# A change to a kernel

A Trainium2 kernel in raw Bass. Each change is traced through the code before it is run; then its result is given, and at the end why.

## The inputs

From the reference program:

~~~python
kernel_name = 'mk_seq_postln_d2_jaxref_r4_341c7e'
~~~

The reference program's inputs, by name, type and shape:

~~~text
L0_attn_x: float32 [4, 512, 512]
L0_attn_qk_w: float32 [512, 512]
L0_attn_vg_w: float32 [1024, 512]
L0_attn_o_w: float32 [512, 512]
L0_attn_a_w: float32 [16, 512]
L0_attn_b_w: float32 [16, 512]
L0_attn_b_bias: float32 [16]
L0_attn_beta_bias: float32 [16]
L0_attn_A_log: float32 [16]
L0_attn_dt_bias: float32 [16]
L0_attn_q_conv_w: float32 [256, 1, 4]
L0_attn_k_conv_w: float32 [256, 1, 4]
L0_attn_v_conv_w: float32 [512, 1, 4]
L0_ffn_gate_weight: float32 [8, 512]
L0_ffn_gate_up_weights: float32 [8, 704, 512]
L0_ffn_down_weights: float32 [8, 512, 352]
L0_ffn_shared_gate_up: float32 [1408, 512]
L0_ffn_shared_down: float32 [512, 704]
L1_attn_in_proj_w: float32 [2048, 512]
L1_attn_conv_w: float32 [1024, 4]
L1_attn_conv_b: float32 [1024]
L1_attn_x_proj_w: float32 [160, 1024]
L1_attn_dt_proj_w: float32 [1024, 128]
L1_attn_dt_proj_b: float32 [1024]
L1_attn_A_log: float32 [1024, 16]
L1_attn_D: float32 [1024]
L1_attn_out_proj_w: float32 [512, 1024]
L1_ffn_W_up: float32 [2048, 512]
L1_ffn_W_gate: float32 [2048, 512]
L1_ffn_W_down: float32 [512, 2048]
~~~

## The kernel

This version passes the check below. Parts that the changes do not touch are left out, as marked.

~~~python
from contextlib import ExitStack
import numpy as np
import concourse.bass as bass
from concourse import mybir
F32 = mybir.dt.float32
F32R = mybir.dt.float32r
BF16 = mybir.dt.bfloat16
U32 = mybir.dt.uint32
ALU = mybir.AluOpType
ACT = mybir.ActivationFunctionType
AX_X = mybir.AxisListType.X
ds = bass.ds
P = 128
B, T, D = 4, 512, 512
KT = D // P
NTOK = B * T
H, DK, DV = 16, 16, 32
CH = 16
NCH = T // CH
HG = 2
# ... lines 21 to 24 left out
E, FE = 8, 352
# ... lines 26 to 28 left out
SC = NC0 - EC
# ... lines 30 to 39 left out
EPS_LN = 1e-5
# ... lines 41 to 44 left out
    def __init__(self, eng, sem, base=0):
        self.eng, self.sem, self.base, self.n = eng, sem, base, 0
    def link(self, ins):
        self.n += 1
        ins.then_inc(self.sem, 1)
        self.eng.wait_ge(self.sem, self.base + self.n)
def build(nc, a, out):
    ctx = ExitStack()
    with ctx:
# ... lines 54 to 57 left out
        def scratch(name, shape):
            return nc.dram_tensor(name, shape, F32).ap()
        nr = [0]
        def rview(at, size, pat=None, **kw):
# ... lines 62 to 66 left out
        xh = [rview(at, 2048, "p (k t) -> p k t", k=KT) for at in (21248, 32000, 25856, 16896)]
# ... lines 68 to 90 left out
        def view(at, size, pat=None, **kw):
            v = ar[:, at:at + size]
            return v.rearrange(pat, **kw) if pat else v
# ... lines 94 to 98 left out
        O = view(12288, 8192, "p (g h t) -> p g h t", g=HG, h=8)
# ... lines 100 to 136 left out
        S = tA[:, 0:512].rearrange("p (s l v) -> p s l v", s=2, l=TL)
# ... lines 138 to 149 left out
        ident = const(P)
        selk = const(2 * 32).rearrange("p (c h) -> p c h", c=2)
        selkT = const(2 * P).rearrange("p (c m) -> p c m", c=2)
        bones = const(P)
# ... lines 154 to 165 left out
        epsc = sb("epsc", [P, 4])
        onesd = sb("onesd", [P, P])
# ... lines 168 to 171 left out
        negA = sb("negA", [H, 1])
        bb = sb("bb", [48, 1])
        wab2 = sb("wab2", [P, KT, 48])
        psum = ctx.enter_context(nc.psum_tensor("psum", [P, 8, 512], F32))
        g_scr = scratch("g_scr", (B, P, 4 * T))
        v_tok = scratch("v_tok", (B, T, H * DV))
# ... lines 178 to 184 stand in the diff
        names = """consts xload wload conv_mm first_ok conv_ok qs_ok g_mm g_free g_out vt_out ab_mm gt_mm gt_a gt_d
        gt_row sq_ok nrm_mm std_ok rinv_ok bc_mm bc_used ab_used dch ach pch ini kx_ok g1_mm g_ev m_out
        m_in t_out t_in v_in pt_ok kx2_ok qx_ok tx_ok ax_ok k_out kc_mm kc_ok ks_mm r_ok tr_mm vn_ok st_mm
        s_ok o_mm o_ok osq_ok ostd_ok og_ok ms_mm kst_ok kst_mm xl_in on2 orv y_mm x_ok zr_out rl_out mk_ok sc_out gt_in0 gt_in1 ln_mean ln_c
        ln_c2 ln_sq ln_var ln_std ln_done out_done lg_mm rt_d rt_a f_du f_g f_u
        f_s f_act xw_in cw_used c_mm c_first c_ok c_sil xp_mm xd_ok bc_out dt_mm dt_ok
        sp_a sp_d sp_f du_ok out_mm res_ok da_ok db_ok sc hc_ok hp_ok red_mm ys_ok dg_ok z_mm z_ok f_gh f_gs
        f_dh f_ds f_hh f_hl xh_ok xl_ok th_ok tl_ok ab_ok sum_mm sc_ok tq_ok t_g t_u t_s
# ... lines 193 to 196 left out
        base = {}
        def renew(new, old, at):
            s[new], base[new] = s[old], at
        def wait(eng, name, n):
            eng.wait_ge(s[name], base.get(name, 0) + n)
        for new, old, at in (
# ... lines 203 to 205 left out
                ("xt_mm", "conv_mm", NQKV * B), ("xt_ok", "first_ok", NQKV * B), ("rk_mm", "gt_mm", B + 2 * NCH), ("sl_ok", "gt_row", B + 2 * NCH),
                ("rk_ini", "sq_ok", B + NCH), ("sh_mm", "nrm_mm", B + 2 * NCH), ("sx_ok", "std_ok", B + 2 * NCH), ("wh_ok", "rinv_ok", B + 2 * NCH),
                ("wl_ok", "bc_mm", 4 * B + 2 * NCH), ("bx_mm", "g_mm", 8 * B), ("bxh_ok", "ab_mm", 2 * B), ("bxl_ok", "gt_a", 2 * B),
                ("bg_mm", "gt_d", 2 * B), ("bu_mm", "qs_ok", NQKV * B), ("bs_ok", "kx_ok", 16 * B), ("ba_ok", "kx2_ok", NCH),
# ... lines 210 to 215 stand in the diff
            renew(new, old, at)
        ring = [("r", 0, 0)]
# ... lines 218 to 226 left out
        def ring_wait(pe, *tile):
# ... lines 228 to 235 left out
            elif kind == "r":
                pe.wait_ge(s["gt_a"], 2 * b + 1)
            elif kind == "k":
                pe.wait_ge(s["kc_ok"], 2 * b + i + 1)
            else:
                pe.wait_ge(s["g_free"], 2 + 8 * b + (4 if kind == "v" else 0) + i + 1)
        lnsq = tmpA[:]
        lnstd = dec[:, 0:2].rearrange("p a t -> p (a t)")
        lnrs = dec[:, 2:4].rearrange("p a t -> p (a t)")
# ... lines 245 to 251 stand in the diff
        hs = [view(at, 512) for at in (36096, 36608, 43008, 43520)]
        ha = [view(at, 512) for at in (37120, 25344, 44032, 44544)]
        XT = view(8192, 8192, "p (t c) -> p t c", t=NTOK // P)
# ... lines 255 to 257 left out
        hsil = tA[:, 768:768 + 2 * FE].rearrange("p (u f) -> p u f", u=2)
        ob = view(40448, 2048, "p (u r c) -> p u r c", u=2, r=2)
# ... lines 260 to 270 stand in the diff
        wtop = view(46464, 32, "p (i t) -> p i t", i=2)
        tri = view(46496, 128)
        rmask = view(46624, 128, "p (e t) -> p e t", e=E)
        tot = view(46752, 128)
        cum = view(46880, 128, "p (e t) -> p e t", e=E)
        jota = view(47008, NBLK)
        c_of, nb_of, cb_of, st_of, ones8 = (view(47032 + E * i, E) for i in range(5))
# ... lines 278 to 297 left out
        ts = view(10240, 1024, "p (s t) -> p s t", s=2)
        tu = view(11264, 1024, "p (s t) -> p s t", s=2)
# ... lines 300 to 323 stand in the diff
        def square_act(act, q):
            act.wait_ge(s["ln_c"], q + 1)
            nc.scalar.activation(lnsq, x[:, :, (q % B) * T:(q % B + 1) * T], ACT.Square).then_inc(s["ln_sq"], 1)
        def root_act(act, q):
            act.wait_ge(s["ln_var"], q + 1)
            nc.scalar.activation(lnstd, psum[:, 7], ACT.Sqrt, bias=epsc[:, 1:2]).then_inc(s["ln_std"], 1)
        def ln_dve(dve, q):
            center_dve(dve, q)
            scale_dve(dve, q)
        def center_dve(dve, q):
            v = nc.vector
            xb = x[:, :, (q % B) * T:(q % B + 1) * T]
            dve.wait_ge(s["ln_mean"], q + 1)
            v.tensor_tensor(xb, xb, psum[:, 7].unsqueeze(1).broadcast_to([P, KT, T]), ALU.subtract).then_inc(s["ln_c"], 1)
        def scale_dve(dve, q):
            root_inverse_dve(dve, q)
            apply_scale_dve(dve, q)
        def root_inverse_dve(dve, q):
            dve.wait_ge(s["ln_std"], q + 1)
            nc.vector.reciprocal(lnrs, lnstd).then_inc(s["ln_c2"], 1)
        def apply_scale_dve(dve, q):
            xb = x[:, :, (q % B) * T:(q % B + 1) * T]
            dve.wait_ge(s["ln_c2"], q + 1)
            nc.vector.tensor_tensor(xb, xb, lnrs.unsqueeze(1).broadcast_to([P, KT, T]), ALU.mult).then_inc(s["ln_done"], 1)
# ... lines 348 to 350 left out
        def mean_pe(pe, q):
            mm = nc.tensor.matmul
            pe.wait_ge(s["x_ok"], q + 1)
            xb = x[:, :, (q % B) * T:(q % B + 1) * T]
# ... lines 355 to 357 left out
        def var_pe(pe, q):
            mm = nc.tensor.matmul
            pe.wait_ge(s["ln_sq"], q + 1)
            for k in range(KT):
                ins = mm(psum[:, 7], onesd[:], lnsq[:, k], start=(k == 0), stop=(k == KT - 1))
            ins.then_inc(s["ln_var"], 1)
# ... lines 364 to 379 left out
        def moe_sync(sp):
# ... lines 381 to 400 left out
            def tokens(k):
                u = k % 2
                if k >= 2:
                    wait(sp, "bx_mm", 2 * (k - 1))
                sp.dma_start(xr[:, u], x_scr[BLK * k:BLK * k + BLK].rearrange("(r p) c -> p r c", p=P)).then_inc(s[f"xr_in{u}"], 16)
            def store(k):
                wait(sp, "bo_ok", 2 * k + 2)
                sp.dma_start(o_scr[BLK * k:BLK * k + BLK].rearrange("(r p) c -> p r c", p=P), ob[:, k % 2]).then_inc(s[f"oo_out{k % 2}"], 16)
# ... lines 409 to 431 left out
        OUT_BANK = 7
# ... lines 433 to 437 left out
        LAST_BANK = (2, 3, 0, 1)
# ... lines 439 to 451 left out
        RING = 6
        bc_in = [(s["bc_in0"], 0), (s["bc_in1"], 0)] + [(s[f"f_gin{u}"], 16 * B * SC // 4) for u in range(4)]
        def wait_bc(eng, k):
            landed, base = bc_in[k % RING]
# ... lines 456 to 528 left out
        def route_consts_pool(pool):
            g = nc.gpsimd
            g.iota(tri, [[1, P]], base=0, channel_multiplier=-1, allow_small_or_imprecise_dtypes=True).then_inc(s["rk_ini"], 1)
            wait(pool, "rk_ini", 1)
            g.tensor_scalar(tri, tri, 0.0, None, ALU.is_gt).then_inc(s["rk_ini"], 1)
            g.memset(rmask, 1.0).then_inc(s["rk_ini"], 1)
            wait(pool, "rk_ini", 3)
            g.memset(rmask[:, :, 0:1], 0.0).then_inc(s["rk_ini"], 1)
            g.memset(ones8, 1.0).then_inc(s["rk_ini"], 1)
            g.iota(jota, [[1, NBLK]], base=0, channel_multiplier=0, allow_small_or_imprecise_dtypes=True).then_inc(s["rk_ini"], 1)
        def moe_pool(pool):
# ... lines 540 to 556 left out
            def add_rows(b):
                for t in range(4):
                    i = 4 * b + t
                    wait(pool, "cm_a", 2 * i + 2)
                    nc.gpsimd.tensor_tensor(ytk[:, t], ytk[:, t], G[b][:, t, 1], ALU.add).then_inc(s["cm_ok"], 1)
# ... lines 562 to 593 left out
        def ternary_pool(pool):
            pool.sem_inc(s["t_act"], 2)
            with pool.Fori(0, B * NC1 // 2) as h:
                for u in range(2):
                    n = 2 * h + u
                    pool.wait_ge(s["t_s"], n + 2)
# ... lines 600 to 608 stand in the diff
                act.wait_ge(s["f_g"], n + 1)
                if n >= 2:
                    act.wait_ge(s["f_act"], n - 1)
# ... lines 612 to 617 left out
            def round_x(b):
                if b == 2:
                    wait(act, "bd_mm", 2 * (NBLK - 1))
                if b == 3:
                    wait(act, "wl_ok", 4 * NBLK)
                cp(xh[b], x[:, :, b * T:(b + 1) * T]).then_inc(s["xh_ok"], 1)
# ... lines 624 to 657 left out
            def scale_rows(i):
                b, t = divmod(i, 4)
                act.wait_ge(s[f"gt_in{b % 2}"], 128 * (b // 2 + 1))
                if i >= 4:
# ... lines 662 to 669 stand in the diff
                    if t < NT:
                        tile_out(t)
# ... lines 672 to 674 left out
                if n == 2:
                    round_x(1)
                for j in {NA - 3: (0,), NA - 2: (1,), NA - 1: (2, 3)}.get(n, ()):
# ... lines 678 to 708 left out
        def scan_act(act):
# ... lines 710 to 714 left out
            def first_tap(b, c):
# ... lines 716 to 720 left out
                nc.scalar.activation(cacc[:, c % 2], psum[:, 4 + c % 2], ACT.Identity, scale=mamc[:, c, 3:4],
                                     bias=mamc[:, c, 4:5]).then_inc(s["c_first"], 1)
# ... lines 723 to 771 left out
            def decay(b, i, t):
# ... lines 773 to 775 left out
                if k % 2 == 0:
                    bank = 6
                    if k or t:
                        act.wait_ge(s["sc"], 4 + (2 * k + 1 if t else 2 * (k - 2) + 2))
                else:
                    bank = 2 + t
# ... lines 782 to 877 left out
        def ternary_act(act):
# ... lines 879 to 891 left out
            def round_x(b, i):
                k = slice(2 * i, 2 * i + 2)
                nc.scalar.copy(txh[:, k], x[:, k, b * T:(b + 1) * T]).then_inc(s["xh_ok"], 1)
            act.wait_ge(s["z_ok"], NDT * B)
            act.wait_ge(s["ln_done"], 2 * B + 1)
            round_x(0, 0)
            round_x(0, 1)
            for b in range(B):
# ... lines 900 to 911 left out
                if b + 1 < B:
                    act.wait_ge(s["ln_done"], 2 * B + b + 2)
# ... lines 914 to 918 left out
            for i in range(2):
                half = slice(256 * i, 256 * i + 256)
                act.wait_ge(s["ln_c"], q + 1 + i)
                nc.scalar.activation(lnsq[:, :, half], x[:, :, q % B * T + 256 * i:q % B * T + 256 * i + 256], ACT.Square).then_inc(s["ln_sq"], 1)
            for i in range(2):
                half = slice(256 * i, 256 * i + 256)
                act.wait_ge(s["ln_var"], q + 1 + i)
                nc.scalar.activation(lnstd[:, half], psum[:, 7 - i, 0:256], ACT.Sqrt, bias=epsc[:, 1:2]).then_inc(s["ln_std"], 1)
        def route_dve(dve, b, ch):
            v = nc.vector
            tb = slice(4 * b, 4 * b + 4)
            dve.wait_ge(s["lg_mm"], b + 1)
            ch.link(v.tensor_copy(r_lg, psum[:, 6, 0:32].rearrange("p (t e) -> p t e", t=4)))
# ... lines 932 to 947 stand in the diff
            wait(dve, "rk_mm", 1)
            in_tile = psum[:, 6, 0:NT * E].rearrange("p (t e) -> p t e", t=NT)
            of_tile = psum[:, 6, NT * E:2 * NT * E].rearrange("p (t e) -> p e t", t=NT)
            tot_e = tot.rearrange("p (e t) -> p e t", e=E)
# ... lines 952 to 954 left out
            ch.link(v.tensor_tensor_scan(cum.rearrange(flat), rmask.rearrange(flat), tot, 0.0, ALU.mult, ALU.add))
# ... lines 956 to 977 left out
        def residual_only(dve, q):
            xb = x[:, :, (q % B) * T:(q % B + 1) * T]
            dve.wait_ge(s["y_mm"], q + 1)
            nc.vector.tensor_tensor(xb, xb, psum[:, 0:4], ALU.add).then_inc(s["x_ok"], 1)
        def moe_dve(dve, ch):
            v = nc.vector
            def split_gu(n):
                u = n % 4
                dve.wait_ge(s[f"f_gin{u}"], 16 * (n // 4 + 1))
                if n >= 2:
                    dve.wait_ge(s["f_u"], n - 1)
                v.tensor_copy(guh[pair(n)], gu[slot(n)]).then_inc(s["f_gh"], 1)
                dve.wait_ge(s["f_gh"], n + 1)
                v.tensor_tensor(gul[pair(n)], gu[slot(n)], guh[pair(n)].bitcast(F32), ALU.subtract).then_inc(s["f_gs"], 1)
# ... lines 992 to 1005 left out
            def rest(n):
# ... lines 1007 to 1009 left out
                v.tensor_tensor(hal[pair(n)], ha[pair(n)], hah[pair(n)].bitcast(F32), ALU.subtract).then_inc(s["f_hl"], 1)
            def rest_x(b):
                dve.wait_ge(s["xh_ok"], b + 1)
                v.tensor_tensor(xl[b], x[:, :, b * T:(b + 1) * T], xh[b].bitcast(F32), ALU.subtract).then_inc(s["xl_ok"], 1)
            def add_shared(b):
                xb = x[:, :, b * T:(b + 1) * T]
# ... lines 1016 to 1018 left out
                v.tensor_tensor(xb, xb, psum[:, 0:4], ALU.add).then_inc(s["sx_ok" if b < B - 1 else "x_ok"], 1)
            def lo(k, j):
# ... lines 1021 to 1023 left out
                v.tensor_tensor(wlo[u][0:p, c0:c1], wraw[u][0:p, c0:c1], whi[u][0:p, c0:c1].bitcast(F32),
                                ALU.subtract).then_inc(s["wl_ok"], 1)
            def tokens_lo(h):
# ... lines 1027 to 1029 left out
                v.tensor_tensor(xbl[:, h % 2].rearrange("p k t -> p (k t)"), psum[:, 6],
                                xbh[:, h % 2].rearrange("p k t -> p (k t)").bitcast(F32), ALU.subtract).then_inc(s["bxl_ok"], 1)
            def act_lo(h):
# ... lines 1033 to 1035 left out
                v.tensor_tensor(atl[:, h % 2], psum[:, 7, 0:384], ath[:, h % 2].bitcast(F32), ALU.subtract).then_inc(s["bal_ok"], 1)
# ... lines 1037 to 1042 left out
            def add_routed(i):
                b, t = divmod(i, 4)
                xt = x[:, :, i * P:(i + 1) * P]
                if t == 0 and b < B - 1:
                    wait(dve, "sx_ok", b + 1)
                wait(dve, "ct_mm", i + 1)
                last = t == 3 and b < B - 1
# ... lines 1050 to 1058 stand in the diff
                    split_dn(n + 1)
                rest(n)
                if n == 0:
# ... lines 1062 to 1066 left out
                for j in {NA - 3: (0,), NA - 2: (1,), NA - 1: (2, 3)}.get(n, ()):
# ... lines 1068 to 1105 left out
        def residual_dve(dve, q):
            xb = x[:, :, (q % B) * T:(q % B + 1) * T]
# ... lines 1108 to 1111 left out
        def residual_tile(dve, b, m):
            xb = x[:, m, b * T:(b + 1) * T]
# ... lines 1114 to 1117 left out
            bank = OUT_BANK if b < B - 1 else LAST_BANK[m]
# ... lines 1119 to 1229 left out
        def ternary_dve(dve):
# ... lines 1231 to 1253 left out
            def residual(b):
                q = 3 * B + b
                xb = x[:, :, b * T:(b + 1) * T]
# ... lines 1257 to 1295 left out
            for m in range(KT):
                xb = x[:, m, q % B * T:q % B * T + T]
# ... lines 1298 to 1300 left out
            for i in range(2):
                xb = x[:, :, q % B * T + 256 * i:q % B * T + 256 * i + 256]
                dve.wait_ge(s["ln_mean"], q + 1 + i)
                v.tensor_tensor(xb, xb, psum[:, 7 - i, 0:256].unsqueeze(1).broadcast_to([P, KT, 256]), ALU.subtract).then_inc(s["ln_c"], 1)
            for i in range(2):
                xb, half = x[:, :, q % B * T + 256 * i:q % B * T + 256 * i + 256], slice(256 * i, 256 * i + 256)
# ... lines 1307 to 1309 left out
                v.tensor_tensor(xb, xb, lnrs[:, half].unsqueeze(1).broadcast_to([P, KT, 256]), ALU.mult).then_inc(s["ln_done"], 1)
        def logits_pe(pe, b):
            pe.wait_ge(s["ln_done"], b + 1)
            if b:
                pe.wait_ge(s["rt_d"], b)
            for t in range(4):
                for k in range(KT):
                    ins = nc.tensor.matmul(psum[:, 6, t * E:(t + 1) * E], x[:, k, b * T + t * P:b * T + (t + 1) * P], gw[:, k],
                                           start=(k == 0), stop=(k == KT - 1))
            ins.then_inc(s["lg_mm"], 1)
        G_BANK, U_BANK = (4, 0), (5, 1)
        NA = 2 * SC
# ... lines 1322 to 1334 left out
        def moe_pe(pe):
# ... lines 1336 to 1371 left out
                    pe.drain().then_inc(s["sh_mm"], 1)
            def tile_in(t):
# ... lines 1374 to 1380 stand in the diff
                for k in range(KT):
                    ins = tr(psum[:, 7, k * P:(k + 1) * P], x[:, k, t * P:(t + 1) * P], ident)
                ins.then_inc(s["xt_mm"], 1)
            def ranks():
                wait(pe, "rk_ini", 2)
                pe.wait_ge(s["rt_d"], B)
                pe.wait_ge(s["mk_ok"], B)
                sel = both.rearrange("p t e -> p (t e)")
                mm(psum[:, 6, 0:NT * E], tri, sel, start=True, stop=True)
                mm(psum[:, 6, NT * E:2 * NT * E], onesd[:], sel, start=True, stop=True).then_inc(s["rk_mm"], 1)
# ... lines 1391 to 1401 left out
            def gate_or_up_b(h, w):
                u = h // 2 % 2
                bank, free, done = ((G_BANK, "bs_ok", "bg_mm"), (U_BANK, "ba_ok", "bu_mm"))[w]
# ... lines 1405 to 1407 left out
                if h == 0:
                    pe.wait_ge(s[("f_s", "f_act")[w]], NA)
# ... lines 1410 to 1446 left out
            def combine_t(i):
                b, t = divmod(i, 4)
# ... lines 1449 to 1453 left out
                for k in range(KT):
                    ins = tr(psum[:, 6, k * P:(k + 1) * P], ytk[:, t, k * P:(k + 1) * P], ident)
# ... lines 1456 to 1466 stand in the diff
                    down(n - 1)
                tile_in(3 * n + 2)
            down(NA - 1)
# ... lines 1470 to 1480 left out
            for n in range(NA, NS2):
                b, part = norm_of(n)
                gate_or_up(n, 0)
                if part == 0:
                    pe.wait_ge(s["ln_std"], B + b)
# ... lines 1486 to 1496 left out
            pe.sem_inc(s["y_mm"], B)
# ... lines 1498 to 1789 left out
        def _(pool):
            ch = Chain(pool, s["pch"])
            nc.gpsimd.memset(epsc[:, 0:1], EPS_L2).then_inc(s["ini"], 1)
            nc.gpsimd.memset(epsc[:, 1:2], EPS_LN).then_inc(s["ini"], 1)
            nc.gpsimd.memset(epsc[:, 2:3], EPS_RMS).then_inc(s["ini"], 1)
            nc.gpsimd.memset(onesd[:], 1.0 / D).then_inc(s["ini"], 1)
# ... lines 1796 to 1798 left out
            for w in range(2):
                nc.gpsimd.tensor_copy(wab2[:, :, 32 * w:32 * w + H], wab[:, :, H * w:H * w + H]).then_inc(s["ini"], 1)
# ... lines 1801 to 1806 left out
            for n in range(16 * B):
# ... lines 1808 to 1811 left out
                if n >= 4:
                    pool.wait_ge(s["g1_mm"], n - 3)
# ... lines 1814 to 1817 left out
            pool.wait_ge(s["g1_mm"], 16 * B)
# ... lines 1819 to 1823 left out
            with pool.Fori(0, NCH // 2) as half:
                for u in range(2):
                    i = 2 * half + u
                    pool.wait_ge(s["tr_mm"], 2 * i + 2)
                    expand(KX[:, u], KQ[:, 0], i, s["kx2_ok"])
# ... lines 1829 to 1840 stand in the diff
        @block.scalar
        def _(act):
            ch = Chain(act, s["ach"])
            act.wait_ge(s["ini"], 4)
            act.sem_inc(s["o_ok"], 2)
            act.wait_ge(s["consts"], 16)
            act.sem_inc(s["g_free"], 2)
            ch.link(nc.scalar.activation(small[0:H, 0:1], hp[0:H, 3:4], ACT.Exp))
            ch.link(nc.scalar.mul(negA[:], small[0:H, 0:1], -1.0))
            ch.link(nc.scalar.activation(bb[32:48], hp[0:H, 1:2], ACT.Identity, bias=hp[0:H, 2:3]))
            gt = [vst[0:H, i] for i in range(4)]
            def keys_copy(b, i):
# ... lines 1853 to 1855 left out
                nc.scalar.copy(key_rows(b, i), psum[:, ring_bank("k", b, i)]).then_inc(s["kc_ok"], 1)
            for b in range(B):
# ... lines 1858 to 1864 left out
                nc.scalar.activation(gt[1], gt[1], ACT.Exp, scale=-1.0).then_inc(s["gt_a"], 1)
# ... lines 1866 to 1868 left out
                nc.scalar.activation(rows[0:H, 0], gt[0], ACT.Exp, scale=negA[:]).then_inc(s["gt_row"], 1)
                for c in range(NQKV + 1):
                    if c < NQKV:
# ... lines 1872 to 1874 left out
                        nc.scalar.activation(acc[:, c % 2], psum[:, ring_bank("c", b, c)], ACT.Identity,
                                             scale=convw[:, c, 3:4]).then_inc(s["first_ok"], 1)
# ... lines 1877 to 1905 left out
            def chain_a(x, y, q=None, n=0):
                if x:
                    hg, i, u = x
                    act.wait_ge(s["ks_mm"], 2 * i + hg + 1)
                    nc.scalar.copy(kst[:, hg], psum[:, 6, 0:P]).then_inc(s["kst_ok"], 1)
                if y:
# ... lines 1912 to 1916 left out
                    nc.scalar.copy(stt[:, g], psum[:, 6, P:2 * P]).then_inc(s["stt_ok"], 1)
                if q is not None:
                    weight_sum_act(act, q, n)
                if x:
                    act.wait_ge(s["tr_mm"], 4 + 2 * i + hg + 1)
                    nc.scalar.copy(vnt[:, hg], psum[:, hg, 0:P]).then_inc(s["vnt_ok"], 1)
                if y:
                    act.wait_ge(s["o_mm"], 4 + 2 * k + g + 1)
                    nc.scalar.copy(O[:, g, :, ds(k * CH, CH)],
                                   psum[:, 2 + g, 0:P].rearrange("p (h i) -> p h i", h=8)).then_inc(s["o_ok"], 1)
# ... lines 1927 to 1932 left out
            for i in range(24, NCH - 1):
                u = i % 2
                chain_a((1, i, u), (0, i, u))
                chain_a((0, i + 1, 1 - u), (1, i, u))
# ... lines 1937 to 1963 stand in the diff
        @block.vector
        def _(dve):
            ch = Chain(dve, s["dch"])
            v = nc.vector
            gt = [vst[0:H, i] for i in range(4)]
# ... lines 1969 to 1974 left out
            def gram_evict(b, k):
                n, l, at = 4 * b + k, k // 2 * B + b, slice(256 * (k % 2), 256 * (k % 2) + 256)
                dve.wait_ge(s["g1_mm"], 4 * n + 4)
                g = psum[:, n % 2].rearrange("p (c w i) -> p c w i", w=2, i=CH)
                v.tensor_tensor(MT[:, l, at].rearrange(c3, i=CH), g[:, :, 0], LTB[:, l, at].rearrange(c3, i=CH), ALU.mult)
                v.tensor_tensor(AT[:, l, at].rearrange(c3, i=CH), g[:, :, 1], LT[:, l, at].rearrange(c3, i=CH), ALU.mult
                                ).then_inc(s["g_ev"], 1)
# ... lines 1982 to 1988 left out
            def inverse_rows(b, i0, i1):
# ... lines 1990 to 1995 left out
                if i1 == CH:
                    dve.sem_inc(s["pt_ok"], 1)
# ... lines 1998 to 2101 left out
            def expand(dst, src, i, done):
                v.tensor_tensor(dst.rearrange("p l (h j) -> p l h j", h=8),
                                src[:, :, ds(i * CH, CH)].unsqueeze(2).broadcast_to([P, B, 8, CH]),
                                bmp.unsqueeze(1).unsqueeze(3).broadcast_to([P, B, 8, CH]), ALU.mult).then_inc(done, 1)
            for hg in range(HG):
                v.memset(S[:, 0, hg * B:hg * B + B], 0.0).then_inc(s["s_ok"], 1)
                v.memset(S[:, 1, hg * B:hg * B + B], 0.0).then_inc(s["dvx"], 1)
            expand(TX[:, 0, 0:B], MT[:, 0:B], 0, s["tx_ok"])
            def chain_v(x, y, more=True):
                if y:
# ... lines 2112 to 2114 left out
                    v.tensor_tensor(Vd[:, ly], psum[:, 4 + g, P:2 * P].rearrange("p (l v) -> p l v", l=B),
                                    dcol[:, ly, ds(k, 1)].broadcast_to([P, B, DV]), ALU.mult).then_inc(s["vd_ok"], 1)
                if x:
# ... lines 2118 to 2120 left out
                    v.tensor_tensor(R[:, lx], psum[:, 4 + hg, 0:P].rearrange("p (l v) -> p l v", l=B),
                                    nbg[:, lx, ds(i, 1)].broadcast_to([P, B, DV]), ALU.mult).then_inc(s["r_ok"], 1)
                    dve.wait_ge(s["o_mm"], 4 + 2 * i + hg - 1)
                    expand(AX_[:, lx], AT[:, lx], i, s["ax_ok"])
                if y:
                    wait(dve, "dvx", 2 * k + g + 1)
                    wait(dve, "s_mm", 2 * k + g + 1)
                    v.tensor_tensor(S[:, 1 - w, ly], S[:, 1 - w, ly], psum[:, 4 + g, 2 * P:3 * P].rearrange("p (l v) -> p l v", l=B),
                                    ALU.add).then_inc(s["s_ok"], 1)
                    if more:
                        dve.wait_ge(s["s_ok"], 2 + 2 * k + g + 1)
# ... lines 2132 to 2137 left out
            with dve.Fori(0, NCH // 2 - 1) as half:
# ... lines 2139 to 2142 left out
            i = NCH - 2
            chain_v((1, i, 0), (0, i, 0))
# ... lines 2145 to 2170 stand in the diff
        @block.tensor
        def _(pe):
# ... lines 2173 to 2186 left out
            def gram_group(b, k):
                n, l = 4 * b + k, k // 2 * B + b
                if n >= 2:
                    pe.wait_ge(s["g_ev"], n - 1)
                for j in range(4):
# ... lines 2192 to 2195 left out
                    ins.then_inc(s["g1_mm"], 1)
            for b in range(B):
                pe.wait_ge(s["xload"], 64)
                xb = xin[:, :, b * T:(b + 1) * T]
# ... lines 2200 to 2203 left out
                def gate_rows(b):
                    xb = xin[:, :, b * T:(b + 1) * T]
# ... lines 2206 to 2263 left out
            def pace(bank, n):
                for _ in range(n):
                    mm(psum[:, bank], pace_l, pace_r, start=True, stop=True)
# ... lines 2267 to 2275 left out
            def chain_t(x, y):
                if x:
# ... lines 2278 to 2285 left out
                    pe.wait_ge(s["s_ok"], 2 + 2 * i + hg - 1)
# ... lines 2287 to 2289 left out
                if y:
                    g, k, w = y
                    wait(pe, "vnt_ok", 2 * k + g + 1)
                    nc.tensor.transpose(psum[:, 4 + g, P:2 * P], vnt[:, g], ident).then_inc(s["vt_mm"], 1)
                if x:
                    pe.wait_ge(s["qx_ok"], i + 1)
                    pe.wait_ge(s["o_ok"], 2 + 2 * i + hg - 1)
# ... lines 2297 to 2299 left out
                    nc.tensor.transpose(psum[:, 4 + hg, 0:P], kst[:, hg], ident).then_inc(s["kst_mm"], 1)
# ... lines 2301 to 2316 left out
                if y:
                    wait(pe, "stt_ok", 2 * k + g + 1)
                    nc.tensor.transpose(psum[:, 4 + g, 2 * P:3 * P], stt[:, g], ident).then_inc(s["s_mm"], 1)
                    pace(6, 2)
            chain_t((0, 0, 0), None)
            for i in range(NCH - 1):
                u = i % 2
                chain_t((1, i, u), (0, i, u))
# ... lines 2325 to 2359 stand in the diff
def kernel(**inp):
    import concourse.bacc as bacc
# ... lines 2362 to 2381 left out
    bones = (p[:, None] // DV == p[None] // DV).astype(f) * f(1 / DV)
# ... lines 2383 to 2396 left out
        np.eye(P, dtype=f), selk, selkT, bones, delta, smask, bmask, dl16, iota8, convw, hp,
# ... lines 2398 to 2447 left out
~~~

## The check

Each version is built for the chip and then run in the instruction-level simulator with its race detector on. The run must end, and the outputs must be finite and agree with the reference within bounds. A version can fail by a data race, a semaphore race, a deadlock, NaN or inf, wrong values, a read of memory that it has not written, or a refusal by the build. The simulator fills memory that was never written with NaN and refuses most reads of bytes that still belong to an earlier tile.

## Change 1, to the kernel above

~~~diff
--- before.py
+++ after.py
@@ -178,7 +178,6 @@
         w_exp = scratch("w_exp", (E, P, WGU))
         x_scr = scratch("x_scr", (NBLK * BLK, D))
         o_scr = scratch("o_scr", (NBLK * BLK, D))
-        o_fm = scratch("o_fm", (B, H * DV, T))
         m_scr = scratch("m_scr", (B, P, HG * T))
         t_scr = scratch("t_scr", (B, P, HG * T))
         k_tok = scratch("k_tok", (T, TL, P))
@@ -210,6 +209,7 @@
                 ("bt_mm", "qx_ok", NCH), ("bah_ok", "tx_ok", NCH), ("bal_ok", "ax_ok", 2 * NCH), ("bd_mm", "ks_mm", 2 * NCH),
                 ("bo_ok", "r_ok", 2 * NCH), ("cm_a", "tr_mm", 4 + 2 * NCH), ("cm_ok", "vn_ok", 2 * NCH), ("pad_ok", "st_mm", 2 * NCH), ("ct_mm", "kst_ok", 2 * NCH),
                 ("cx_ok", "kst_mm", 2 * NCH),
+                ("o_re", "g_ev", 4 * B), ("ob_mm", "g1_mm", 16 * B), ("ln_b", "pt_ok", B), ("hs_ok", "kc_ok", 2 * B),
                 ("w_in0", "m_in", 128 * B), ("w_in1", "t_out", 128 * B), ("xr_in0", "xload", 64 + 96),
                 ("xr_in1", "wload", 48 + 96), ("tg_in0", "ab_in0", 96), ("tg_in1", "ab_in1", 96), ("tg_in2", "v_in1", 128),
                 ("tg_in3", "o_out0", 16), ("td_in0", "o_out1", 16), ("td_in1", "o_out2", 16), ("oo_out0", "g_out", 64), ("oo_out1", "vt_out", 64)):
@@ -245,7 +245,9 @@
         ot = view(37888, 4096, "p (s k t) -> p s k t", s=2, k=KT)
         gl = view(41984, 4096, "p (s k t) -> p s k t", s=2, k=KT)
         osq = view(34560, 2048, "p (k t) -> p k t", k=KT)
-        ostd = view(20480, 2048, "p (k t) -> p k t", k=KT)
+        ostd = view(32000, P)
+        hsel = view(32128, 128, "p (j i) -> p j i", j=KT)
+        hselT = view(32256, 512, "p (j m) -> p j m", j=KT)
         wo = view(23808, 2048, "p (k m) -> p k m", k=KT)
         gu = [view(at, 2 * D) for at in (25856, 26880, 27904, 28928, 29952, 30976)]
         dn = [view(at, D) for at in (29952, 30464, 30976, 31488, 32000, 32512)]
@@ -260,11 +262,11 @@
         G = [view(at, 4096, "p (t i c) -> p t i c", t=4, i=2) for at in (8192, 12288, 8192, 21248)]
         ytk = view(39936, 2048, "p (u c) -> p u c", u=4)
         rt = view(37632, 256)
-        r_e = rt[:, 0:32].rearrange("p (t e) -> p t e", t=4)
+        r_e4 = view(33536, 128, "p (t e) -> p t e", t=NTOK // P)
         r_top = rt[:, 32:64].rearrange("p (t e) -> p t e", t=4)
         r_ixf = rt[:, 64:96].rearrange("p (t e) -> p t e", t=4)
         r_lg = rt[:, 96:128].rearrange("p (t e) -> p t e", t=4)
-        r_sum = rt[:, 128:132]
+        r_sum = rt[:, 128:144]
         NT = NTOK // P
         hot = view(46080, 256, "p (i t e) -> p i t e", i=2, t=NT)
         both = view(46336, 128, "p (t e) -> p t e", t=NT)
@@ -300,24 +302,43 @@
         ta = view(12288, 1024, "p (s t) -> p s t", s=2)
         bc_scr = scratch("bc_scr", (B, 2 * NS, T))
         def attn_post_sync(sp):
-            def store(b):
-                sp.dma_start(o_fm[b].rearrange("(g v) t -> v g t", v=DV),
-                             O[DV * b:DV * b + DV].rearrange("p g h t -> p (g h) t")).then_inc(s[f"o_out{b}"], 16)
+            def gates(b):
+                if b >= 2:
+                    sp.wait_ge(s["og_ok"], 4 * (b - 1))
+                sp.dma_start(gl[:, b % 2].rearrange("p k t -> p (k t)"), g_scr[b]).then_inc(s[f"ol_in{b % 2}"], 16)
+            def tokens(b):
+                sp.dma_start(x[:, :, b * T:(b + 1) * T], a["x"][:, :, b * T:(b + 1) * T]).then_inc(s[f"o_out{b}"], 16)
+            gates(0)
+            sp.dma_start(wo, a["wo"]).then_inc(s["xl_in"], 16)
             for b in range(B):
-                u = b % 2
-                if b == 0:
-                    store(0)
-                if b >= 2:
-                    sp.wait_ge(s["y_mm"], b - 1)
-                sp.dma_start(gl[:, u].rearrange("p k t -> p (k t)"), g_scr[b]).then_inc(s[f"ol_in{u}"], 16)
-                sp.wait_ge(s[f"o_out{b}"], 16)
-                sp.dma_start(ot[:, u], o_fm[b].rearrange("(k p) t -> p k t", p=P)).then_inc(s[f"ol_in{u}"], 16)
-                if b == 0:
-                    for n in range(1, B):
-                        store(n)
-                    sp.dma_start(wo, a["wo"]).then_inc(s["xl_in"], 16)
-                if b == 1:
-                    sp.dma_start(x, a["x"]).then_inc(s["xl_in"], 16)
+                if b:
+                    gates(b)
+                tokens(b)
+        rowq = [slice(32 * q, 32 * q + 32) for q in range(4)]
+        colq = [slice(P * q, P * q + P) for q in range(4)]
+        def var_rows_pe(pe, q):
+            pe.wait_ge(s["ln_sq"], q + 1)
+            for k in range(KT):
+                for r, t in zip(rowq, colq):
+                    ins = nc.tensor.matmul(psum[r, 7, 0:P], onesd[:, 0:32], lnsq[:, k, t], start=(k == 0), stop=(k == KT - 1))
+            ins.then_inc(s["ln_var"], 1)
+        def root_rows_act(act, q):
+            act.wait_ge(s["ln_var"], q + 1)
+            nc.scalar.activation(lnstd[:, 0:P], psum[:, 7, 0:P], ACT.Sqrt, bias=epsc[:, 3:4], scale=1.0 / 256).then_inc(s["ln_std"], 1)
+        def inverse_rows_dve(dve, q):
+            dve.wait_ge(s["ln_std"], q + 1)
+            if q:
+                wait(dve, "ln_b", q)
+            nc.vector.reciprocal(lnrs[:, 0:P], lnstd[:, 0:P]).then_inc(s["ln_c2"], 1)
+        def spread_rows_pe(pe, q):
+            pe.wait_ge(s["ln_c2"], q + 1)
+            for r, t in zip(rowq, colq):
+                ins = nc.tensor.matmul(psum[:, 7, t], onesd[r, :], lnrs[r, 0:P], start=True, stop=True)
+            ins.then_inc(s["ln_b"], 1)
+        def apply_rows_dve(dve, q):
+            xb = x[:, :, q * T:(q + 1) * T]
+            wait(dve, "ln_b", q + 1)
+            nc.vector.tensor_tensor(xb, xb, psum[:, 7].unsqueeze(1).broadcast_to([P, KT, T]), ALU.mult).then_inc(s["ln_done"], 1)
         def ln_act(act, q):
             square_act(act, q)
             root_act(act, q)
@@ -600,9 +621,6 @@
                     pool.wait_ge(s["t_up"], n + 2)
                     pool.wait_ge(s["tl_ok"], n + 1)
                     nc.gpsimd.tensor_tensor(ta[:, u], ts[:, u], tu[:, u], ALU.mult).then_inc(s["t_act"], 1)
-        def route_exp(act, b):
-            act.wait_ge(s["rt_d"], b + 1)
-            nc.scalar.activation(r_e, r_e, ACT.Exp).then_inc(s["rt_a"], 1)
         def moe_act(act):
             cp = nc.scalar.copy
             def silu(n):
@@ -662,8 +680,6 @@
                     wait(act, "ct_mm", i - 3)
                 for w, o in ((0, ytk[:, t]), (1, G[b][:, t, 1])):
                     nc.scalar.activation(o, G[b][:, t, w], ACT.Identity, scale=wtop[:, w, i:i + 1]).then_inc(s["cm_a"], 1)
-            act.wait_ge(s["ln_done"], B)
-            round_x(0)
             for n in range(NA):
                 silu(n)
                 for t in (3 * n, 3 * n + 1):
@@ -932,16 +948,18 @@
             for t in range(4):
                 ch.link(v.max(r_top[:, t], r_lg[:, t]))
                 ch.link(v.max_index(r_ix[:, t], r_top[:, t], r_lg[:, t]))
-            v.tensor_tensor(r_e, r_top, r_top[:, :, 0:1].broadcast_to([P, 4, E]), ALU.subtract).then_inc(s["rt_d"], 1)
+            v.tensor_tensor(r_e4[:, tb], r_top, r_top[:, :, 0:1].broadcast_to([P, 4, E]), ALU.subtract).then_inc(s["rt_d"], 1)
             ch.link(v.tensor_copy(r_ixf, r_ix[:]))
             io = iota8.unsqueeze(1).broadcast_to([P, 4, E])
             for i in range(2):
                 ch.link(v.tensor_tensor(hot[:, i, tb], r_ixf[:, :, i:i + 1].broadcast_to([P, 4, E]), io, ALU.is_equal))
             v.tensor_tensor(both[:, tb], hot[:, 0, tb], hot[:, 1, tb], ALU.add).then_inc(s["mk_ok"], 1)
-            dve.wait_ge(s["rt_a"], b + 1)
-            ch.link(v.tensor_reduce(r_sum, r_e, AX_X, ALU.add))
-            ch.link(v.reciprocal(wtop[:, 0, tb], r_sum))
-            ch.link(v.tensor_tensor(wtop[:, 1, tb], r_e[:, :, 1], wtop[:, 0, tb], ALU.mult))
+        def route_weights_dve(dve, ch):
+            v = nc.vector
+            dve.wait_ge(s["rt_a"], 1)
+            ch.link(v.tensor_reduce(r_sum, r_e4, AX_X, ALU.add))
+            ch.link(v.reciprocal(wtop[:, 0], r_sum))
+            ch.link(v.tensor_tensor(wtop[:, 1], r_e4[:, :, 1], wtop[:, 0], ALU.mult))
         def slots_dve(dve, ch):
             v = nc.vector
             wait(dve, "rk_ini", 6)
@@ -1050,9 +1068,15 @@
                 v.tensor_tensor(xt, xt, psum[:, 6].rearrange("p (k m) -> p k m", k=KT), ALU.add).then_inc(s["x_ok"] if last else s["cx_ok"], 1)
             rest_x(0)
             split_gu(0)
+            inverse_rows_dve(dve, B - 1)
             split_dn(0)
+            apply_rows_dve(dve, B - 1)
+            route_dve(dve, B - 2, ch)
+            split_gu(1)
+            route_dve(dve, B - 1, ch)
+            route_weights_dve(dve, ch)
             for n in range(NA):
-                if n + 1 < NA:
+                if 0 < n < NA - 1:
                     split_gu(n + 1)
                 gate_times_up(n)
                 if n + 1 < NA:
@@ -1374,7 +1398,6 @@
                 if t >= NT:
                     return
                 if t == 0:
-                    pe.wait_ge(s["ln_std"], B)
                     pe.wait_ge(s["ln_done"], B)
                 else:
                     wait(pe, "xt_ok", t)
@@ -1456,11 +1479,17 @@
                 ins.then_inc(s["ct_mm"], 1)
             for n in range(NA):
                 gate_or_up(n, 0)
-                tile_in(3 * n)
+                if n == 0:
+                    spread_rows_pe(pe, B - 1)
+                else:
+                    tile_in(3 * n)
+                if n == 1:
+                    ranks()
                 gate_or_up(n, 1)
+                if n == 0:
+                    logits_pe(pe, B - 1)
+                    tile_in(0)
                 tile_in(3 * n + 1)
-                if n == 0:
-                    ranks()
                 if n == NA - 1:
                     tokens_t(0)
                 if n:
@@ -1829,12 +1858,17 @@
                     expand(QX[:, u], QT, i, s["qx_ok"])
                     pool.wait_ge(s["t_in"], 16 * B)
                     expand(TX[:, u, B:], MT[:, B:], i, s["tp_ok"])
-            for b in range(B):
-                u = b % 2
-                pool.wait_ge(s[f"ol_in{u}"], 32 * (b // 2 + 1))
-                if b == 1:
-                    route_consts_pool(pool)
-                nc.gpsimd.tensor_tensor(gl[:, u], gl[:, u], ot[:, u], ALU.mult).then_inc(s["og_ok"], 1)
+            pool.wait_ge(s["o_ok"], 2 + 2 * NCH)
+            g = nc.gpsimd
+            g.memset(epsc[:, 3:4], EPS_LN / 256).then_inc(s["hs_ok"], 1)
+            wait(pool, "hs_ok", 1)
+            for n, r in enumerate(rowq):
+                ch.link(g.iota(hsel[r], [[-4, KT], [1, 32]], base=-n, channel_multiplier=0, allow_small_or_imprecise_dtypes=True))
+                ch.link(g.iota(hselT[r].rearrange("p j (a m) -> p j a m", a=4), [[-4, KT], [-1, 4], [0, 32]], base=0,
+                               channel_multiplier=1, allow_small_or_imprecise_dtypes=True))
+            g.tensor_scalar(hsel, hsel, 0.0, 1.0 / DV, ALU.is_equal, ALU.mult).then_inc(s["hs_ok"], 1)
+            g.tensor_scalar(hselT, hselT, 0.0, None, ALU.is_equal).then_inc(s["hs_ok"], 1)
+            route_consts_pool(pool)
             moe_pool(pool)
             scan_pool(pool)
             ternary_pool(pool)
@@ -1937,27 +1971,30 @@
             chain_a((1, NCH - 1, 1), (0, NCH - 1, 1))
             chain_a(None, (1, NCH - 1, 1))
             def o_square(b):
-                act.wait_ge(s[f"ol_in{b % 2}"], 32 * (b // 2 + 1))
                 if b:
-                    act.wait_ge(s["ms_mm"], 4 * b)
-                nc.scalar.activation(osq, ot[:, b % 2], ACT.Square).then_inc(s["osq_ok"], 1)
+                    act.wait_ge(s["ms_mm"], b)
+                for j in range(KT):
+                    wait(act, "o_re", 4 * b + j + 1)
+                    nc.scalar.activation(osq[:, j], psum[:, 4 + j % 2], ACT.Square).then_inc(s["osq_ok"], 1)
             def o_root(b):
                 if b:
-                    act.wait_ge(s["on2"], 4 * b)
-                for j in range(4):
-                    act.wait_ge(s["ms_mm"], 4 * b + j + 1)
-                    nc.scalar.activation(ostd[:, j], psum[:, 4 + j % 2], ACT.Sqrt, bias=epsc[:, 2:3]).then_inc(s["ostd_ok"], 1)
+                    wait(act, "ob_mm", 4 * b)
+                act.wait_ge(s["ms_mm"], b + 1)
+                nc.scalar.activation(ostd, psum[:, 4, 0:P], ACT.Sqrt, bias=epsc[:, 2:3]).then_inc(s["ostd_ok"], 1)
             o_square(0)
             o_root(0)
+            wait(act, "hs_ok", 1)
             for b in range(B):
                 if b + 1 < B:
                     o_square(b + 1)
                     o_root(b + 1)
-                if b:
-                    route_exp(act, b - 1)
+                else:
+                    act.wait_ge(s["ln_done"], 1)
+                    nc.scalar.copy(xh[0], x[:, :, 0:T]).then_inc(s["xh_ok"], 1)
                 square_act(act, b)
-                root_act(act, b)
-            route_exp(act, B - 1)
+                root_rows_act(act, b)
+            act.wait_ge(s["rt_d"], B)
+            nc.scalar.activation(r_e4, r_e4, ACT.Exp).then_inc(s["rt_a"], 1)
             moe_act(act)
             scan_act(act)
             ternary_act(act)
@@ -2145,26 +2182,41 @@
             chain_v((0, i + 1, 1), (1, i, 0))
             chain_v((1, i + 1, 1), (0, i + 1, 1), more=False)
             chain_v(None, (1, i + 1, 1), more=False)
-            def gated(b):
-                dve.wait_ge(s["og_ok"], b + 1)
-                for j in range(4):
-                    dve.wait_ge(s["ostd_ok"], 4 * b + j + 1)
-                    v.reciprocal(ostd[:, j], ostd[:, j]).then_inc(s["orv"], 1)
-                    dve.wait_ge(s["orv"], 4 * b + j + 1)
-                    v.tensor_tensor(ot[:, b % 2, j], ostd[:, j], gl[:, b % 2, j], ALU.mult).then_inc(s["on2"], 1)
+            def times_gate(b):
+                u = b % 2
+                dve.wait_ge(s[f"ol_in{u}"], 16 * (b // 2 + 1))
+                if b >= 2:
+                    dve.wait_ge(s["y_mm"], b - 1)
+                for j in range(KT):
+                    dve.wait_ge(s["osq_ok"], 4 * b + j + 1)
+                    v.tensor_tensor(ot[:, u, j], psum[:, 4 + j % 2], gl[:, u, j], ALU.mult).then_inc(s["og_ok"], 1)
+            def inverse_root(b):
+                dve.wait_ge(s["ostd_ok"], b + 1)
+                v.reciprocal(ostd, ostd).then_inc(s["orv"], 1)
+            def times_inverse(b):
+                u = b % 2
+                for j in range(KT):
+                    dve.wait_ge(s["og_ok"], 4 * b + j + 1)
+                    wait(dve, "ob_mm", 4 * b + j + 1)
+                    v.tensor_tensor(ot[:, u, j], ot[:, u, j], psum[:, 5 - j % 2], ALU.mult).then_inc(s["on2"], 1)
             scales_dve(dve, ch)
-            gated(0)
+            times_gate(0)
+            inverse_root(0)
+            times_inverse(0)
             for b in range(B):
                 if b + 1 < B:
-                    gated(b + 1)
-                if b == 0:
-                    dve.wait_ge(s["xl_in"], 32)
+                    times_gate(b + 1)
+                dve.wait_ge(s[f"o_out{b}"], 16)
                 residual_only(dve, b)
-                if b:
-                    route_dve(dve, b - 1, ch)
+                if b + 1 < B:
+                    inverse_root(b + 1)
                 center_dve(dve, b)
-                scale_dve(dve, b)
-            route_dve(dve, B - 1, ch)
+                if b + 1 < B:
+                    times_inverse(b + 1)
+                    if b:
+                        route_dve(dve, b - 1, ch)
+                    inverse_rows_dve(dve, b)
+                    apply_rows_dve(dve, b)
             moe_dve(dve, ch)
             scan_dve(dve)
             ternary_dve(dve)
@@ -2325,35 +2377,64 @@
                 chain_t((0, i + 1, 1 - u), (1, i, u))
             chain_t((1, NCH - 1, 1), (0, NCH - 1, 1))
             chain_t(None, (1, NCH - 1, 1))
+            def values_back(b, j):
+                bank = 4 + j % 2
+                if j >= 2:
+                    pe.wait_ge(s["og_ok"], 4 * b + j - 1)
+                elif b:
+                    pe.wait_ge(s["on2"], 4 * b)
+                for r, w in enumerate(rowq):
+                    g, h = divmod(4 * j + r, 8)
+                    ins = mm(psum[w, bank], ident[rowq[b], rowq[b]], O[rowq[b], g, h], start=True, stop=True)
+                ins.then_inc(s["o_re"], 1)
             def mean_squares(b):
-                pe.wait_ge(s["osq_ok"], b + 1)
-                if b == 0:
-                    pe.wait_ge(s["s_ok"], 2 + 2 * NCH)
-                for j in range(4):
-                    if 4 * b + j >= 2:
-                        pe.wait_ge(s["ostd_ok"], 4 * b + j - 1)
-                    mm(psum[:, 4 + j % 2], bones, osq[:, j], start=True, stop=True).then_inc(s["ms_mm"], 1)
+                pe.wait_ge(s["osq_ok"], 4 * b + 4)
+                pe.wait_ge(s["og_ok"], 4 * b + 3)
+                for j in range(KT):
+                    for r, t in zip(rowq, colq):
+                        ins = mm(psum[r, 4, 0:P], hsel[:, j], osq[:, j, t], start=(j == 0), stop=(j == KT - 1))
+                ins.then_inc(s["ms_mm"], 1)
+            def spread_roots(b):
+                pe.wait_ge(s["orv"], b + 1)
+                for j in range(KT):
+                    if j == 0:
+                        pe.wait_ge(s["og_ok"], 4 * b + 4)
+                    elif j >= 2:
+                        pe.wait_ge(s["on2"], 4 * b + j - 1)
+                    for r, t in zip(rowq, colq):
+                        ins = mm(psum[:, 5 - j % 2, t], hselT[r, j], ostd[r, :], start=True, stop=True)
+                    ins.then_inc(s["ob_mm"], 1)
+            pe.wait_ge(s["o_ok"], 2 + 2 * NCH)
+            pe.wait_ge(s["s_ok"], 2 + 2 * NCH)
             pe.wait_ge(s["ab_ok"], 48)
-            pe.wait_ge(s["s_ok"], 2 + 2 * NCH)
             mm(psum[:, 7, 0:48], onesd[:], small[:, 16:64], start=True, stop=True).then_inc(s["sum_mm"], 1)
+            for j in range(KT):
+                values_back(0, j)
+            wait(pe, "hs_ok", 3)
             mean_squares(0)
+            spread_roots(0)
+            pe.wait_ge(s["xl_in"], 16)
             for b in range(B):
-                if b + 1 < B:
-                    mean_squares(b + 1)
                 pe.wait_ge(s["on2"], 4 * (b + 1))
-                pe.wait_ge(s["xl_in"], 32)
                 if b:
                     pe.wait_ge(s["x_ok"], b)
                 for m in range(KT):
                     for k in range(KT):
                         ins = mm(psum[:, m], wo[:, k, m * P:(m + 1) * P], ot[:, b % 2, k], start=(k == 0), stop=(k == KT - 1))
+                    if m == 0 and b:
+                        spread_rows_pe(pe, b - 1)
+                    if m in (1, 2) and b + 1 < B:
+                        values_back(b + 1, 2 * m - 2)
+                        values_back(b + 1, 2 * m - 1)
                 ins.then_inc(s["y_mm"], 1)
+                if b + 1 < B:
+                    mean_squares(b + 1)
                 if b:
                     logits_pe(pe, b - 1)
                 mean_pe(pe, b)
-                pace(0, 11)
-                var_pe(pe, b)
-            logits_pe(pe, B - 1)
+                if b + 1 < B:
+                    spread_roots(b + 1)
+                var_rows_pe(pe, b)
             moe_pe(pe)
             scan_pe(pe)
             ternary_pe(pe)
~~~

### Trace

1. The hunks in order.
- `o_fm` is removed.
- New names: `o_re` on `g_ev` (base 16), `ob_mm` on `g1_mm` (64), `ln_b` on `pt_ok` (4), `hs_ok` on `kc_ok` (8).
- `ostd` shrinks to 128 columns at 32000; `hsel` at 32128 and `hselT` at 32256 to 32768 are new.
- `r_e` becomes `r_e4` at 33536; `r_sum` widens to 16.
- SP drops the O round trip and loads `gl`, `wo` and `x` per batch; five new row-wise norm helpers use bank 7.
- `route_exp` and the opening `round_x(0)` of `moe_act` go.
- The routing weights are computed once, after `rt_a` 1.
- `moe_dve` takes batch 3's norm and two routes.
- `tile_in(0)` loses its `ln_std` wait; `ranks` moves to n = 1.
- Pool builds `epsc[:, 3:4]`, `hsel`, `hselT`.
- ACT, DVE and PE rebuild the output norm in banks 4 and 5.

2. Bases. `gram_evict` increments `g_ev` once per n = 4b+k, 16 times. The pool waits for `g1_mm` at `16 * B`. `kc_ok` is waited at `2 * b + i + 1`, at most 8. The loop around `pt_ok` is left out. The three visible bases agree. The `o_out` semaphores still get one DMA of 16, which matches `("tg_in3", "o_out0", 16)`.

3. Norm values. `onesd` is 1/512, so `var_rows_pe` leaves the variance of token quarter r on 32 partitions. Sqrt with scale 1/256 and bias eps/256 gives std/16, and the reciprocal 16/std. `spread_rows_pe` sums 32 rows of (1/512)(16/std), which is 1/std. ACT reads `epsc[:, 3:4]` after `wait(act, "hs_ok", 1)`.

4. Head values. `values_back` takes head 4j+r through `divmod(4 * j + r, 8)` into quadrant r, the layout of the old `(k p)` reload. `hsel` is 1/32 where i − 4j − n = 0, so row i of each quadrant holds head i's mean square; rows 16 to 31 hold 0 and become sqrt(eps), finite. `hselT` is 1 where channel = 4j+a. Does the channel count from the slice start at 32, 64, 96? The Trainium skill does not say; this stays open. PE reads both selectors after `wait(pe, "hs_ok", 3)`.

5. Accumulation groups. `mean_squares` and `var_rows_pe` keep four groups open in one bank, at `psum[r, 4, 0:P]` and `psum[r, 7, 0:P]`. Each group has its own quadrant, and the Trainium skill, "PSUM — Partial Sum Buffer", states that a start clears bits only in the quadrants written and that column tiles may share a bank. `values_back` uses one row tile, `rowq[b]`, and four column tiles, which is the same allowed form.

6. Banks 4 and 5 across engines, batch 0. PE fills j = 0 (bank 4), ACT squares after `o_re` 1, DVE reads after `osq_ok` 1. j = 2 waits `og_ok` 1, j = 3 waits `og_ok` 2. `mean_squares(0)` writes bank 4 after `osq_ok` 4 and `og_ok` 3. `spread_roots(0)` waits `orv` 1, which follows ACT's read of bank 4; j = 0 waits `og_ok` 4 for bank 5; j = 2 and 3 wait `on2` 1 and 2. For batch 1, j = 0 and 1 wait `on2` 4; for batch 3, `on2` 12. No two engines meet in these banks.

7. The matmuls inside `spread_roots`. For j = 0 the loop issues `mm(psum[:, 5 - j % 2, t], hselT[r, j], ostd[r, :], start=True, stop=True)` four times. The operands start at SBUF partitions 0, 32, 64 and 96 with 32 rows each. Each output covers all 128 partitions of bank 5, at columns 0, 128, 256, 384, with 128 fp32 columns. Only the last carries `then_inc`, and no wait or drain stands between them. The Trainium skill, "TensorE: Matmul & The Clock Gate", states that the operands' start partition sets the row tile and that matmuls in distinct row groups run concurrently, starting a few nanoseconds apart. Program order of start and end therefore does not separate them. Is one bank allowed for them? The PSUM page named in step 5 says that different row tiles cannot use one bank at once, that software must synchronise them, and that such writes into one bank and quadrant raised the collision error at four or more columns. Disjoint columns do not help. These four writes are a bank conflict, present on every schedule.

8. `spread_rows_pe` has the same form: `psum[:, 7, t], onesd[r, :], lnrs[r, 0:P]`, four row tiles into bank 7, unsynchronised. It first runs at b = 1, m = 0, after `spread_roots(0)`.

9. Bank 7 across engines. `var_rows_pe` follows `ln_sq`, hence `ln_c`; the spread follows `ln_c2`, hence `ln_std`; `apply_rows_dve` follows `ln_b`. `logits_pe(pe, b - 1)` waits `ln_done` b ahead of `mean_pe(pe, b)`. `tile_in(0)` keeps `ln_done` 4, which comes after ACT's root, so the dropped `ln_std` wait is covered.

10. Cycles. Trip b = 1 on PE: `on2` 8 and `x_ok` 1 come from DVE's trip 0; the spread needs `ln_c2` 1, issued there too. `values_back(2, 2)` needs `og_ok` 9; DVE reaches `times_gate(2)` after `apply_rows_dve(0)`, served at m = 0, and `y_mm` 1 is met. `spread_roots(2)` at j = 2 needs `on2` 9, behind `center_dve(1)`, whose mean PE has already issued. Trip 3: ACT copies `xh[0]` after `ln_done` 1; DVE runs `rest_x(0)`, `split_gu(0)`, then the reciprocal that PE's spread needs. `logits_pe(3)` needs `rt_d` 3 from `route_dve(2)`, which precedes it. The waits of `gate_or_up` and the place of `slots_dve` are left out. The printed waits form no cycle.

11. Aliases. `xh[1]` spans 32000 to 34048 and covers `r_e4`. `round_x(1)` comes at n = 2, after `silu(2)` waits `f_act` 1; `gate_times_up(0)` follows the chained reads of `route_weights_dve` on DVE, though its increment line is left out. `xh[0]` at 21248 to 23296 lies between `O` (ends 20480) and `wo` (23808). `dn` slots at 32000 and 32512 overlap `ostd`, `hsel`, `hselT`, and SP has lost its `y_mm` waits; the load waits in `moe_sync` are left out. `gl` is reloaded after `og_ok` 4 and 8, `ot` rewritten after `y_mm`, `ostd` after `ob_mm` 4b, `osq` after `ms_mm` b.

12. Weighing. Values, counts and cross-engine waits hold on the printed lines. The row-tile writes of step 7 are a certain conflict by the stated rule and are met first, in `spread_roots(0)` on bank 5; step 8 repeats it later. The iota channel and the `dn` overlap are only possible. The forecast is a PSUM bank conflict reported as a data race, with a pass likely only if these TensorE writes are treated as ordered by the queue.

Verdict before the run: it fails with a data race (chance of passing: 33 in 100).

### Result

The version failed with a data race.

~~~text
PsumBankConflict: PSUM bank conflict (core 0): PE WRITE(psum) and the earlier PE WRITE(psum) both use PSUM bank 5, partitions 0-31, and nothing orders them: the earlier instruction is PE instruction #2522 and engine PE is only synchronized with PE instructions through #2521. PSUM collision: two Tensor Engine matmuls from different row tiles (stationary operands at SBUF partitions 0 and 32, tiling mode 32x128) write the same PSUM bank quadrant (partitions 0-127 and 0-127) without ordering. The PE array runs different row tiles of one tiling mode concurrently; on trn2 this is NRT error 1004 (PSUM_COLLISION) at 4 or more fp32 columns per matmul and silently wrong sums at 1-2 columns.
Prior Instruction I-15733 :  PE Matmult wait:S[og_ok]>=4 out=[dt.float32@psum_set+2560:[[4096, 128], [1, 128]]] in=[dt.float32@arena_set+32000:[[47104, 32], [1, 128]], dt.float32@arena_set+32256:[[47104, 32], [1, 128]]] start_tensor_calc=True stop_tensor_calc=True tile_size=(32, 128) tile_position=(0, 0) 
Current Instruction I-15734 :  PE Matmult out=[dt.float32@psum_set+2688:[[4096, 128], [1, 128]]] in=[dt.float32@arena_set+1539328:[[47104, 32], [1, 128]], dt.float32@arena_set+1539584:[[47104, 32], [1, 128]]] start_tensor_calc=True stop_tensor_calc=True tile_size=(32, 128) tile_position=(32, 0) 
~~~

## Trying a fix

Step 7 found this: #2522 (row tile 0) and the next matmul (row tile 32), the first two of `spread_roots(0)`, write bank 5 unordered. Each row-tile matmul needs its completion awaited before the next. Step 8's `spread_rows_pe` gets the same cure on bank 7, with the counts scaled by four.

~~~diff
--- before.py
+++ after.py
@@ -329,14 +329,14 @@
             dve.wait_ge(s["ln_std"], q + 1)
             if q:
-                wait(dve, "ln_b", q)
+                wait(dve, "ln_b", 4 * q)
             nc.vector.reciprocal(lnrs[:, 0:P], lnstd[:, 0:P]).then_inc(s["ln_c2"], 1)
         def spread_rows_pe(pe, q):
             pe.wait_ge(s["ln_c2"], q + 1)
-            for r, t in zip(rowq, colq):
-                ins = nc.tensor.matmul(psum[:, 7, t], onesd[r, :], lnrs[r, 0:P], start=True, stop=True)
-            ins.then_inc(s["ln_b"], 1)
+            for n, (r, t) in enumerate(zip(rowq, colq)):
+                nc.tensor.matmul(psum[:, 7, t], onesd[r, :], lnrs[r, 0:P], start=True, stop=True).then_inc(s["ln_b"], 1)
+                wait(pe, "ln_b", 4 * q + n + 1)
         def apply_rows_dve(dve, q):
             xb = x[:, :, q * T:(q + 1) * T]
-            wait(dve, "ln_b", q + 1)
+            wait(dve, "ln_b", 4 * q + 4)
             nc.vector.tensor_tensor(xb, xb, psum[:, 7].unsqueeze(1).broadcast_to([P, KT, T]), ALU.mult).then_inc(s["ln_done"], 1)
         def ln_act(act, q):
@@ -1979,5 +1979,5 @@
             def o_root(b):
                 if b:
-                    wait(act, "ob_mm", 4 * b)
+                    wait(act, "ob_mm", 16 * b)
                 act.wait_ge(s["ms_mm"], b + 1)
                 nc.scalar.activation(ostd, psum[:, 4, 0:P], ACT.Sqrt, bias=epsc[:, 2:3]).then_inc(s["ostd_ok"], 1)
@@ -2198,5 +2198,5 @@
                 for j in range(KT):
                     dve.wait_ge(s["og_ok"], 4 * b + j + 1)
-                    wait(dve, "ob_mm", 4 * b + j + 1)
+                    wait(dve, "ob_mm", 16 * b + 4 * j + 4)
                     v.tensor_tensor(ot[:, u, j], ot[:, u, j], psum[:, 5 - j % 2], ALU.mult).then_inc(s["on2"], 1)
             scales_dve(dve, ch)
@@ -2402,7 +2402,7 @@
                     elif j >= 2:
                         pe.wait_ge(s["on2"], 4 * b + j - 1)
-                    for r, t in zip(rowq, colq):
-                        ins = mm(psum[:, 5 - j % 2, t], hselT[r, j], ostd[r, :], start=True, stop=True)
-                    ins.then_inc(s["ob_mm"], 1)
+                    for n, (r, t) in enumerate(zip(rowq, colq)):
+                        mm(psum[:, 5 - j % 2, t], hselT[r, j], ostd[r, :], start=True, stop=True).then_inc(s["ob_mm"], 1)
+                        wait(pe, "ob_mm", 16 * b + 4 * j + n + 1)
             pe.wait_ge(s["o_ok"], 2 + 2 * NCH)
             pe.wait_ge(s["s_ok"], 2 + 2 * NCH)
~~~

Every row-tile matmul now completes before the next starts, so no two can meet in bank 5, 4 or 7. Each new wait follows its own increment, so it adds no cycle. The ACT and DVE waits count 16 per batch on `ob_mm` and four on `ln_b`. The risks are a later user of these two semaphores on a left-out line, and faults hidden so far, such as the `dn` slots over `ostd` and `hselT`. A pass is more likely than not. Chance of passing: 70 in 100.

The patched version passed the check.

The run confirms the patched version in the simulator, not on a chip. The patch cures the fault and gives up the overlap of the row tiles in both helpers. Waiting after the fourth matmul of a `spread_roots` group orders more than needed, as the next j uses the other bank. "Every row-tile matmul now completes before the next starts" holds only there: `values_back` is unchanged, with one row tile per batch. The `spread_rows_pe` hunk was not tested alone.

## Why change 1 failed

The deciding rule comes from the Trainium skill, "PSUM — Partial Sum Buffer": different row tiles may not write one bank at once, even at disjoint columns, and software must order them. The 128 fp32 columns per matmul lie in the range of four or more that raised error 1004 on a chip.

Before the change, `mm(psum[:, 4 + j % 2], bones, osq[:, j], ...)` and `var_pe` with `onesd[:]` contracted over all 128 partitions. One row tile filled the array, so queue order was enough.

The trace in hindsight. Step 7 decided it, and step 12 ranked it first. Step 1 slips in two details that do not bear on the fault: `inverse_rows_dve` touches no PSUM bank, so four of the five helpers use bank 7, and `wo` is loaded once, not per batch. The first run's message settles the closing doubt of step 12: queue order does not order these writes. Step 8's second conflict was never reported by a run, because the check stopped earlier and the patched version orders those lines too. The patched version leaves the iota lines and the `dn` slots as they were and passes, so the doubts of steps 4 and 11 caused no failure in the simulator. Steps 2, 10 and 11 rested partly on left-out lines: the `pt_ok` loop, the `gate_or_up` waits, the `f_act` increment and the `moe_sync` waits.

To carry over. When a change slices matmul operands at different start partitions (0, 32, 64, 96), list each matmul's output bank and quadrants. Two row tiles of one tiling mode that share a bank and quadrant need separate banks or an order that starts the later matmul only after the earlier has completed, such as a wait on the earlier matmul's own increment, whatever their columns. The vendor's rule names the whole bank, so different quadrants are no licence to leave the order out.
